# A change to a kernel

A Trainium2 kernel in raw Bass. Each change is traced through the code before it is run; then its result is given, and at the end why.

## The inputs

From the reference program:

~~~python
kernel_name = 'mk_adaln_d1_jaxref_r8_2598e1'
~~~

The reference program's inputs, by name, type and shape:

~~~text
L0_attn_x: float32 [16, 256, 256]
L0_attn_w0: float32 [2, 128, 128]
L0_attn_w1: float32 [2, 128, 128]
L0_attn_w2: float32 [2, 128, 128]
L0_attn_W_qkv: float32 [256, 768]
L0_attn_W_lr: float32 [256, 6]
L0_attn_b_lr: float32 [6]
L0_attn_W_proj: float32 [256, 256]
L0_attn_onorm_w: float32 [128]
L0_ffn_gate_w: float32 [64, 256]
L0_ffn_w_gate: float32 [64, 176, 256]
L0_ffn_w_up: float32 [64, 176, 256]
L0_ffn_w_down: float32 [64, 256, 176]
L0_ffn_sh_gate: float32 [352, 256]
L0_ffn_sh_up: float32 [352, 256]
L0_ffn_sh_down: float32 [256, 352]
L0_c: float32 [16, 256]
L0_wmod: float32 [256, 1536]
~~~

## The kernel

This version passes the check below. Parts that the changes do not touch are left out, as marked.

~~~python
from contextlib import ExitStack
import numpy as np
import concourse.bass as bass
from concourse import mybir
F32 = mybir.dt.float32
BF16 = mybir.dt.bfloat16
I32 = mybir.dt.int32
ACT = mybir.ActivationFunctionType
ALU = mybir.AluOpType
AX_X = mybir.AxisListType.X
P = 128
B, L, D = 16, 256, 256
H, HD = 2, 128
KD = D // P
N = B * L
UPB = L // P
NLR = 3 * H
CH = 64
NC = L // CH
BG = 4
NG = B // BG
E, TOPK = 64, 6
F, FS = 176, 352
CAP = 2 * ((N * TOPK + E - 1) // E)
CT = CAP // P
TT = N // P
RT = P // 2
NT = -(-((N * TOPK + E * (RT - 1)) // RT) // 16) * 8
WRING = 8
OB = 4
UP = 2 * F * KD
WROW = UP + 2 * D
FM = 112
# ... lines 34 to 36 left out
ROW = D + 8
ZR = CT // 2
ROWS_KEPT = 10
KEEP = -(-(CAP + BG * L) // P) * P
STRETCH = KEEP + P
BUF_ROWS = E * STRETCH + P
TILES_AHEAD = 8
XR = TT // 2
KS = -(-FS // P)
# ... lines 46 to 65 left out
    def __init__(self, sems, name, per, step=1, ahead=False):
# ... lines 67 to 87 left out
def make_identity(nc, pool, ident, done, value=1.0):
# ... lines 89 to 92 left out
def phase_qkv(nc, T, first, firstT, wproj, onorm, wgate):
    NX, NY = 5, 3
    NQ = 3 * D + NLR
    with ExitStack() as ctx:
        sems = ctx.enter_context(PhaseSems(nc))
        def sb(name, shape, dt=F32):
            return ctx.enter_context(nc.sbuf_tensor("q_" + name, shape, dt))
        def ps(name, shape, dt=F32):
            return ctx.enter_context(nc.psum_tensor("q_" + name, shape, dt))
        ident = sb("ident", [P, P])
# ... lines 103 to 115 left out
        hT = sb("hT", [P, 2, KD, UPB, P])
# ... lines 117 to 126 left out
        psH = ps("psH", [P, 2, KD, UPB, P])
# ... lines 128 to 139 left out
        block = ctx.enter_context(nc.Block(no_gpsimd_drain=True))
        xv = T["x"].rearrange("b (u p) d -> b p u d", p=P)
        steps = range(-1, B + 4)
        def real(b):
            return 0 <= b < B
        @block.sync
        def _(sp):
# ... lines 147 to 150 left out
            def store_kv(b):
                sp.wait_ge(scaled, (b + 1) * UPB)
                rows = slice(b * L, (b + 1) * L)
# ... lines 154 to 159 left out
            def load_first(n):
                dst, key = (first, "") if n < 6 else (firstT, "T")
# ... lines 162 to 217 left out
        def _(pe):
            def turn_h(b):
# ... lines 220 to 271 left out
        def _(act):
            def keep_h(b):
                act.wait_ge(turned_h, b + 1)
                if b >= 2:
                    act.wait_ge(made_q, (b - 1) * UPB)
                for k in range(KD):
                    act.activation(hT[:, b % 2, k, :, :].rearrange("p u t -> p (u t)"),
                                   psH[:, b % 2, k, :, :].rearrange("p u t -> p (u t)"), ACT.Identity,
                                   scale=modT[:, KD + k, b:b + 1], bias=modT[:, k, b:b + 1]).then_inc(kept_h, 1)
# ... lines 281 to 286 left out
            def silu(b, u):
                act.wait_ge(made_q, b * UPB + u + 1)
                if b >= NY:
                    act.wait_ge(kv_out[b % NY], 16 * (b // NY))
                    act.wait_ge(turned_y, (b - NY + 1) * UPB)
                act.activation(y[:, b % NY, u, :], psQ[:, u, 0:3 * D], ACT.Silu).then_inc(silu_d, 1)
# ... lines 293 to 456 left out
def phase_fast_weights(nc, T, z, key, keys, mask, run, identf, ones, low, rows, dest, first, firstT, wproj, onorm, wgate):
# ... lines 458 to 461 left out
    LOTS, Q = 3, 4
# ... lines 463 to 469 left out
    with ExitStack() as ctx:
        sems = ctx.enter_context(PhaseSems(nc))
        def sb(name, shape, dt=F32):
            return ctx.enter_context(nc.sbuf_tensor("f_" + name, shape, dt))
# ... lines 474 to 526 left out
        sd, sgd, usd, u2d, ppd, dgd, dhbd, hidd = (sig(n, 1) for n in (
            "s", "sg", "us", "u2", "pp", "dg", "dhb", "hid"))
        ghalf = sig("ghalf", LOTS)
        gps, xd, sqd, xtp, xtd = (sig(n, LOTS) for n in ("gps", "x", "sq", "xtp", "xt"))
# ... lines 531 to 554 left out
        block = ctx.enter_context(nc.Block(no_gpsimd_drain=True))
# ... lines 556 to 580 left out
        def _(sp):
            def load_kv(x, it):
# ... lines 583 to 588 left out
                if it or x:
                    for s2 in range(2):
                        rows = slice(CH * s2, CH * s2 + CH)
                        sp.dma_start(kv[rows, x, :], kvv[x, s2, g, c, :, :]).then_inc(k_in[x].sem, 16)
                        sp.dma_start(lr[rows, x, :], lrv[x, s2, g, c // 2, c % 2, :, :]).then_inc(k_in[x].sem, 16)
# ... lines 594 to 599 left out
            def load_x(i):
                g, c = i // (2 * NC), i // 2 % NC
                if i >= 4:
                    sp.wait_ge(x1_d, X1 * (i - 3))
                for s2 in range(2):
                    sp.dma_start(xin[CH * s2:CH * s2 + CH, i % 4, :], xv[i % 2, s2, g, c, :, :]).then_inc(x_in[i % 4], 16)
# ... lines 606 to 611 left out
            def store_x1(i):
                sp.wait_ge(x1_d, X1 * (i + 1))
                sp.dma_start(T["xh"][i // 2, :, i % 2, 0, :], x1[:, i % 4, :]).then_inc(x1_out[i % 4], 16)
            def store_h(i):
                sp.wait_ge(kept_x, i + 1)
                sp.dma_start(T["xh"][i // 2, :, i % 2, 1, :], h2T[:, i % 4, :, :].rearrange("p k t -> p (k t)")).then_inc(h_out[i % 4], 16)
            def fill(e):
                sp.dma_start(T["buf"][e * STRETCH:e * STRETCH + P, :], blank[:, 0, :]).then_inc(filled, 16)
# ... lines 620 to 625 left out
            sp.dma_start(T["buf"][E * STRETCH:E * STRETCH + P, :], blank[:, 0, :]).then_inc(filled, 16)
# ... lines 627 to 651 left out
        def _(pe):
            freed = [None, None]
            def spare_bank(b, sem, value):
                if freed[b] is not None:
                    pe.wait_ge(*freed[b])
                freed[b] = (sem, value)
# ... lines 658 to 681 left out
            def grad(x, m, b2, h):
                rows, cols = slice(CH * b2, CH * b2 + CH), slice(h * HD, (h + 1) * HD)
# ... lines 684 to 708 left out
            def turn(x, it, m, b):
                if it == 0:
                    pe.wait_ge(consts, 8)
                pe.wait_ge(xd[x].sem, xd[x].at(it, m + 1))
# ... lines 713 to 716 left out
            def row_sums(x, it):
                pe.wait_ge(xd[x].sem, xd[x].at(it, LOTS))
# ... lines 719 to 812 left out
            def turn_x(x, it, b):
# ... lines 814 to 844 left out
        def _(act):
            def copy(dst, src, done, scale=1.0):
                act.activation(dst, src, ACT.Copy, scale=scale).then_inc(done.sem, 1)
# ... lines 848 to 900 left out
            def o_keep(x, it, b):
# ... lines 902 to 905 left out
                act.activation(onT[:, x, :, :].rearrange("p k t -> p (k t)"), spare[:, b, 0:D], ACT.Copy).then_inc(kept_o, 1)
            def h_keep(x, it, b):
# ... lines 908 to 912 left out
                act.activation(h2T[:, i % 4, :, :].rearrange("p k t -> p (k t)"), spare[:, b, 0:D], ACT.Copy).then_inc(kept_x, 1)
            def l_keep(x, it, b):
# ... lines 915 to 923 left out
                lo, hi = (0 if i < TT else E), (2 * E if i else E)
                act.activation(lz[:, i % 2, lo:hi], spare[:, b, lo:hi], ACT.Copy).then_inc(kept_l, 1)
# ... lines 926 to 935 left out
        def _(v):
            v.memset(ones_b[:, :], 1.0).then_inc(consts, 1)
            v.memset(ones_f[:, :], 1.0).then_inc(consts, 1)
            def first_norms():
                for m in range(LOTS):
                    v.tensor_tensor(wsq[:, 0, m, :, :], firstT[:, m, :, :], firstT[:, m, :, :], ALU.mult).then_inc(firstsq, 1)
# ... lines 942 to 960 left out
            def gate(x, it):
                v.wait_ge(sd[x].sem, sd[x].at(it, 1))
                v.tensor_tensor(sg[:, x, :], prod[:, x, W0, 0:D], s[:, x, :], ALU.mult).then_inc(sgd[x].sem, 1)
            def slope(x, it):
                v.wait_ge(sgd[x].sem, sgd[x].at(it, 1))
# ... lines 966 to 979 left out
            def token_dhb(x, it):
                v.wait_ge(k_in[x].sem, k_in[x].at(it, 8))
                v.wait_ge(td[x].sem, td[x].at(it, 1))
                v.wait_ge(sgd[x].sem, sgd[x].at(it, 1))
                scaled(dhb, x, prod[:, x, W2, 0:D], 2, sg).then_inc(dhbd[x].sem, 1)
            def token_hid(x, it):
                v.wait_ge(k_in[x].sem, k_in[x].at(it, 8))
                v.wait_ge(tb[x].sem, tb[x].at(it, 1))
                v.wait_ge(sgd[x].sem, sgd[x].at(it, 1))
# ... lines 989 to 991 left out
            def squares(x, it, m):
                v.wait_ge(xd[x].sem, xd[x].at(it, m + 1))
# ... lines 994 to 1016 left out
            def update(x, it, m):
                v.wait_ge(t3p[x].sem, t3p[x].at(it, m + 1))
                v.tensor_tensor(WT[:, m, x, :, :], bank(x, m), weights(x, it)[1][m], ALU.add).then_inc(wud[x].sem, 1)
# ... lines 1020 to 1072 left out
            def pick(x, it):
# ... lines 1074 to 1089 left out
                v.tensor_scalar(mask[:, i, :], marked[:, x, 0:E], 1.5, None, ALU.is_gt).then_inc(pick_d, 1)
                v.wait_ge(pick_d, PICK * (i + 1) - 1)
                v.wait_ge(pick_d, PICK * (i))
                v.tensor_tensor(run[:, i + 1, :], run[:, i, :], mask[:, i, :], ALU.add).then_inc(pick_d, 1)
            def place(x, it):
# ... lines 1095 to 1099 left out
                v.tensor_tensor(key[:, i, :], key[:, i, :], mask[:, i, :], ALU.mult).then_inc(place_d, 1)
                v.wait_ge(place_d, PLACE * (i + 1) - 3)
                v.max(keys[:, i, :], key[:, i, :]).then_inc(place_d, 1)
                v.wait_ge(place_d, PLACE * (i + 1) - 2)
                v.tensor_scalar(dest[:, i, :], keys[:, i, :], -1.0, None, ALU.add).then_inc(place_d, 1)
                if i == 0:
                    v.wait_ge(w_scaled, KD + 1)
                v.tensor_tensor(rows[:, i % RR, D:ROW], keys[:, i, :], code[:, i, :], ALU.add).then_inc(place_d, 1)
# ... lines 1108 to 1114 left out
        def _(pool):
# ... lines 1116 to 1164 left out
            def send(x, it, part):
                lo, hi = quota[2 * it + x]
                parts = [lo + (hi - lo) * n // 6 for n in (0, 1, 5, 6)]
                for j in range(parts[part], parts[part + 1]):
# ... lines 1169 to 1174 left out
                    pool.indirect_dma_start(out=T["buf"], out_offset=bass.IndirectOffsetOnAxis(dest[:, i, k:k + 1], 0),
                                            in_=rows[:, i % RR, :], in_offset=None).then_inc(rows_out[i % RR // 2], 16)
# ... lines 1177 to 1194 left out
def load_expert(sp, T, wexp, ex, buf, done):
    up = wexp[:, :, 0:UP].rearrange("p b (k n) -> p b k n", k=KD)
    for c, key in enumerate(("wgT", "wuT")):
        sp.dma_start(up[:, bass.ds(buf, 1), :, c * F:(c + 1) * F].rearrange("p b k n -> p (b k) n"),
                     T[key].rearrange("e (k p) n -> e p k n", p=P)
                     [bass.ds(ex, 1), :, :, :].rearrange("e p k n -> (e p) k n")).then_inc(done, 16)
    sp.dma_start(wexp[:, bass.ds(buf, 1), UP:UP + D].rearrange("p b n -> p (b n)"),
                 T["wdT"][bass.ds(ex, 1), 0:P, :].rearrange("e p n -> (e p) n")).then_inc(done, 16)
    rest = T["wdT"][bass.ds(ex, 1), FM:F, :].rearrange("e p n -> (e p) n")
    for low in (0, P - RT):
        sp.dma_start(wexp[low:low + RT, bass.ds(buf, 1), UP + D:WROW].rearrange("p b n -> p (b n)"), rest).then_inc(done, 16)
def phase_route(nc, T, ident, z, mask, run, ones, low, valid, slot, beyond, need, first_row, freed, wexp, rows, dest, rows_out):
    TC = -(-NT // RT)
    NP = TC * RT
    with ExitStack() as ctx:
        sems = ctx.enter_context(PhaseSems(nc))
        sems.adopt(rows_out)
        def sb(name, shape, dt=F32):
            return ctx.enter_context(nc.sbuf_tensor("t_" + name, shape, dt))
# ... lines 1214 to 1246 left out
        s_pool, s_count, s_end, s_row, s_left, s_v, s_exp, s_rank, s_w, s_sent = (sems.take("t_" + n) for n in (
            "pool", "count", "end", "row", "left", "v", "exp", "rank", "w", "sent"))
        block = ctx.enter_context(nc.Block(no_gpsimd_drain=True))
        marks = {}
        @block.vector
        def _(v):
# ... lines 1253 to 1340 left out
            step(v.tensor_copy(need[:, :], psV[0:1, 3, 0:2 * NT]), "need")
# ... lines 1342 to 1347 left out
            for g in range(NG):
                v.wait_ge(s_rank, g + 1)
                step(v.tensor_scalar(valid[:, g * 2 * NC:(g + 1) * 2 * NC, :].rearrange("p (c x) e -> p x c e", x=2),
                                     psV[:, g, :].rearrange("p (x c e) -> p x c e", x=2, c=NC), float(CAP), None, ALU.is_lt))
            settle()
        @block.scalar
# ... lines 1354 to 1358 left out
        @block.sync
        def _(sp):
            for ex in range(FIRST):
                load_expert(sp, T, wexp, ex, ex, s_w)
            sp.wait_ge(s_w, 80 * FIRST)
        @block.tensor
        def _(pe):
# ... lines 1366 to 1385 left out
            for g in range(NG):
                if g == 2:
                    pe.wait_ge(s_v, marks["need"])
                for x in range(2):
                    dst = psV[:, g, x * NC * E:(x + 1) * NC * E].rearrange("p (c e) -> p c e", c=NC)
                    mine = mask[:, g * 2 * NC + x:g * 2 * NC + x + 2 * NC - 1:2, :]
                    pe.matmul(dst, early[:, :], mine, start=True, stop=False)
# ... lines 1393 to 1396 left out
        @block.gpsimd
        def _(pool):
            pool.iota(eidx[:, :], pattern=[[1, E]], base=0, channel_multiplier=0,
                      allow_small_or_imprecise_dtypes=True).then_inc(s_pool, 1)
            pool.iota(tcol[:, :], pattern=[[P, TC]], base=0, channel_multiplier=2,
                      allow_small_or_imprecise_dtypes=True).then_inc(s_pool, 1)
            pool.iota(lane[:, :], pattern=[[1, 2]], base=0, channel_multiplier=1,
                      allow_small_or_imprecise_dtypes=True).then_inc(s_pool, 1)
            for i in range(TT - LATE, TT):
                for k in range(TOPK):
                    pool.indirect_dma_start(out=T["buf"], out_offset=bass.IndirectOffsetOnAxis(dest[:, i, k:k + 1], 0),
                                            in_=rows[:, i % ROWS_KEPT, :], in_offset=None).then_inc(s_sent, 16)
# ... lines 1409 to 1418 stand in the diff
            return ctx.enter_context(nc.sbuf_tensor("e_" + name, shape, dt))
        def ps(name, shape, dt=F32):
            return ctx.enter_context(nc.psum_tensor("e_" + name, shape, dt))
        xg = [sb(f"xg{i}", [P, ROW]) for i in range(GB)]
        rank = sb("rank", [P, TOPK])
        ranked = sb("ranked", [P, 2, TOPK])
        mine = sb("mine", [P, 2])
# ... lines 1426 to 1443 stand in the diff
            "tot", "chosen", "sum", "den", "valid", "weight"))
        gi = [sems.take(f"e_gi{i}") for i in range(GB)]
        out = [sems.take(f"e_out{i}") for i in range(OB)]
        xp, xd, gup, sgd, hd, hp, htd, dp, eod = (sems.take("e_" + n) for n in (
            "xp", "x", "gup", "sg", "h", "hp", "ht", "dp", "eo"))
        weighed, next_in = sems.take("e_weighed"), sems.take("e_next_in")
        def numbers(engine, table, lo, hi, n):
            _, values = nc.values_load_multi_w_load_instructions(
                table[0:1, 2 * n:2 * n + 4], [engine], min_val=lo, max_val=hi, skip_runtime_bounds_check_because=IN_RANGE)
            return {n + i // 2: values[i // 2 * 2:i // 2 * 2 + 2] for i in (0, 2)}
        def thru(n):
            return TILES_AHEAD + 1 + n
        def real(n, lag):
            return 0 <= n - lag < NT
        @block.sync
        def _(sp):
            sp.sem_inc(ready, FIRST)
            for m in range(2, GB, 2):
                for i, starts in numbers(mybir.EngineType.SP, first_row, 0, E * STRETCH, m).items():
                    for h, at in enumerate(starts):
                        sp.dma_start(xg[i][h * RT:(h + 1) * RT, :], T["buf"][bass.ds(at, RT), :]).then_inc(gi[i], 16)
            for m in range(2):
                sp.wait_ge(gi[m], 32)
            for ex in range(FIRST, NB):
                load_expert(sp, T, wexp, ex, ex, w_in)
                sp.wait_ge(w_in, (ex - FIRST + 1) * 80)
                sp.sem_inc(ready, 1)
            def load_pair(q):
                sp.dma_start(xh[:, q, :, :, :].rearrange("p t a d -> p (t a d)"),
                             T["xh"][q, :, :, :, :].rearrange("p t a d -> p (t a d)")).then_inc(next_in, 16)
            PER = (E - NB) // (XR - 2)
            for q in range(XR - 2):
                with sp.Fori(NB + q * PER, NB + (q + 1) * PER) as ex:
                    sp.wait_ge(dp, sp.value_load(freed[0:1, bass.ds(ex, 1)], min_val=1, max_val=TILES_AHEAD + NT))
                    sp.sem_inc(carrier, 1)
                    load_expert(sp, T, wexp, ex, ex % NB, w_in)
# ... lines 1480 to 1482 left out
            for dst, src in ((wsh[:, :, 0:FS], T["sgT"]), (wsh[:, :, FS:], T["suT"]), (wdn[:, 0:KS - 1, :], T["sdT"][0:(KS - 1) * P, :])):
                sp.dma_start(dst, src.rearrange("(k p) n -> p k n", p=P)).then_inc(next_in, 16)
            sp.dma_start(wdn[0:TAIL, KS - 1, :], T["sdT"][(KS - 1) * P:FS, :]).then_inc(next_in, 16)
            for q in range(XR - 2, XR):
                load_pair(q)
        @block.gpsimd
        def _(pool):
            pool.iota(rank[:, :], pattern=[[1, TOPK]], base=1, channel_multiplier=0,
                      allow_small_or_imprecise_dtypes=True).then_inc(rank_d, 1)
            def has_come(m):
                pool.wait_ge(ready, pool.value_load(need[0:1, 2 * m + 1:2 * m + 2], min_val=1, max_val=E))
                pool.sem_inc(present, 1)
            for m in range(SEEN):
                has_come(m)
            for n in range(NT):
                if n + SEEN < NT:
                    has_come(n + SEEN)
                pool.wait_ge(goes_d, n + 1)
                pool.wait_ge(eod, thru(n))
                pool.sem_inc(carrier, 1)
                pool.indirect_dma_start(out=T["y"], out_offset=bass.IndirectOffsetOnAxis(goes[:, n:n + 1], 0),
                                        in_=eo[:, n % OB, :], in_offset=None,
                                        bounds_check=N * TOPK - 1, oob_is_err=False).then_inc(out[n % OB], 16)
        @block.tensor
        def _(pe):
            for s in (xp, gup, hp, dp):
                pe.sem_inc(s, TILES_AHEAD)
            at = {}
            def find(n):
                for m, (e1, _) in numbers(mybir.EngineType.PE, need, 1, E, n).items():
# ... lines 1513 to 1603 stand in the diff
                    load_x(m, h)
            find_experts(0)
            keep_up(0)
# ... lines 1607 to 1642 stand in the diff
                v.sem_inc(s, TILES_AHEAD)
            def weights(n):
                part, tiles = n // 4, slice(n % 4 * 8, n % 4 * 8 + 8)
                pt, wt = p[:, tiles, 0:E], mask[:, tiles, :]
                if part == 0:
                    v.tensor_reduce(tot[:, tiles], pt, AX_X, ALU.add).then_inc(tot_d, 1)
                elif part == 1:
                    v.wait_ge(tot_d, 4)
                    v.tensor_tensor(pt, pt, wt, ALU.mult).then_inc(chosen_d, 1)
                elif part == 2:
# ... lines 1653 to 1656 left out
                    v.scalar_tensor_tensor(out=den[:, :], in0=tot[:, :], scalar=1e-20, in1=den[:, :], op0=ALU.mult, op1=ALU.add).then_inc(den_d, 1)
                elif n == 13:
                    v.wait_ge(den_d, 1)
                    v.reciprocal(den[:, :], den[:, :]).then_inc(den_d, 1)
                elif part == 4:
                    v.wait_ge(den_d, 2)
                    v.tensor_tensor(pt, pt, valid[:, tiles, :], ALU.mult).then_inc(valid_d, 1)
                elif part == 5:
                    v.wait_ge(valid_d, n - 19)
# ... lines 1666 to 1676 stand in the diff
                    v.wait_ge(goes_d, n - 1)
                v.scalar_tensor_tensor(out=ranked[:, n % 2, :], in0=xg[n % GB][:, D:D + TOPK], scalar=slot[:, n:n + 1], in1=rank[:, :],
                                       op0=ALU.is_equal, op1=ALU.mult, accum_out=mine[:, n % 2:n % 2 + 1]).then_inc(mine_d, 1)
            def weigh(n):
                if n < WEIGHTS:
                    weights(n)
                if WEIGHTS <= n < WEIGHTS + TT * TOPK:
                    m = n - WEIGHTS
                    t, k = m // TOPK, m % TOPK
                    if m == 0:
                        v.wait_ge(weight_d, 4)
                    if m >= 2:
                        v.wait_ge(weighed, m - 1)
                    v.scalar_tensor_tensor(out=picked[:, m % 2, :], in0=key[:, t, :], scalar=keys[:, t, k:k + 1], in1=p[:, t, 0:E],
# ... lines 1691 to 1702 stand in the diff
                                ALU.add, ALU.max).then_inc(goes_d, 1)
# ... lines 1704 to 1735 stand in the diff
    GR = 5
    with ExitStack() as ctx:
        def sb(name, shape, dt=F32):
            return ctx.enter_context(nc.sbuf_tensor("c_" + name, shape, dt))
        def ps(name, shape, dt=F32):
            return ctx.enter_context(nc.psum_tensor("c_" + name, shape, dt))
        g = sb("g", [P, GR, TOPK, D])
        gb = sb("gb", [P, 2, 2, D])
# ... lines 1744 to 1749 left out
        psG = ps("psG", [P, 2, 512])
        psU = ps("psU", [P, 2, 512])
        psT = ps("psT", [P, 2, 512])
        psD = ps("psD", [P, 2, 512])
        made_gu, silu_d, hs_d, turned, kept, made_d, weighed, gate_d, summed = (sems.take("c_" + n) for n in (
            "gu", "silu", "hs", "turned", "kept", "made", "weighed", "gate", "summed"))
        g_in = [sems.take(f"c_g_in{i}") for i in range(GR)]
        gb_in = [sems.take(f"c_gb_in{i}") for i in range(4)]
        out = [sems.take(f"c_out{i}") for i in range(4)]
# ... lines 1759 to 1761 left out
        def halves():
            return ((0, slice(0, CH)), (1, slice(CH, P)))
        def real(t):
            return 0 <= t < TT
        @block.sync
        def _(sp):
            def load_gb(x, grp):
                if grp >= 2:
                    sp.wait_ge(gate_d, (grp - 1) * 2 * NC - 1 + x)
                for s2, rows in halves():
                    sp.dma_start(gb[rows, x, grp % 2, :], mv[x, s2, grp:grp + 1, 3, :].broadcast_to([CH, D])).then_inc(gb_in[2 * x + grp % 2], 16)
            def load(t):
# ... lines 1774 to 1776 left out
                for s2, rows in halves():
                    sp.dma_start(g[rows, t % GR, :, :].rearrange("p k d -> p (k d)"), yv[x, s2, grp, c, :, :]).then_inc(g_in[t % GR], 16)
                if t % (2 * NC) < 2:
                    load_gb(x, grp)
            for s in placed["out"]:
                sp.wait_ge(s, 16 * (NT // OB))
# ... lines 1783 to 1785 left out
                sp.wait_ge(out[i], 32 * (TT // 4))
        @block.tensor
        def _(pe):
            def gate_up(t):
                if t >= 2:
                    pe.wait_ge(hs_d, t - 1)
                for ps_, lo in ((psG, 0), (psU, FS)):
                    for k in range(KD):
                        mm = pe.matmul(ps_[:, t % 2, 0:FS], xh[:, t // 2, t % 2, 1, k * P:(k + 1) * P], wsh[:, k, lo:lo + FS], start=(k == 0), stop=(k == KD - 1))
                mm.then_inc(made_gu, 1)
            def turn(t):
                pe.wait_ge(hs_d, t + 1)
                if t >= 2:
                    pe.wait_ge(kept, t - 1)
                for k in range(KS):
                    n = P if k < KS - 1 else TAIL
                    mm = pe.transpose(psT[0:n, t % 2, k * P:(k + 1) * P], hs[:, t % 2, k * P:k * P + n], ident[:, :])
                mm.then_inc(turned, 1)
            def down(t):
                pe.wait_ge(kept, t + 1)
                if t == 0:
                    pe.wait_ge(*placed["eod"])
                if t >= 2:
                    pe.wait_ge(weighed, (t - 2) * TOPK + 1)
                for k in range(KS):
                    n = P if k < KS - 1 else TAIL
                    mm = pe.matmul(psD[:, t % 2, 0:D], hsT[0:n, t % 2, k, :], wdn[0:n, k, :], start=(k == 0), stop=(k == KS - 1))
                mm.then_inc(made_d, 1)
            pe.wait_ge(*placed["next_in"])
            for t in range(TT + 2):
                if real(t):
                    gate_up(t)
                if real(t - 2):
                    down(t - 2)
                if real(t - 1):
                    turn(t - 1)
        @block.scalar
        def _(act):
            def silu(t):
                act.wait_ge(made_gu, t + 1)
                if t >= 2:
                    act.wait_ge(hs_d, t - 1)
                act.activation(sg[:, t % 2, :], psG[:, t % 2, 0:FS], ACT.Silu).then_inc(silu_d, 1)
            def keep(t):
                act.wait_ge(turned, t + 1)
                if t >= 2:
                    act.wait_ge(made_d, t - 1)
                act.activation(hsT[:, t % 2, 0:KS - 1, :].rearrange("p k t -> p (k t)"), psT[:, t % 2, 0:(KS - 1) * P], ACT.Copy)
                act.activation(hsT[0:TAIL, t % 2, KS - 1, :], psT[0:TAIL, t % 2, (KS - 1) * P:KS * P], ACT.Copy).then_inc(kept, 1)
            def store(t):
                act.wait_ge(summed, t + 1)
                for s2, rows in halves():
                    act.dma_start(ov[t % 2, s2, t // (2 * NC), t // 2 % NC, :, :], y[rows, t % 4, :]).then_inc(out[t % 4], 16)
            for t in range(TT + 5):
                if real(t):
                    silu(t)
# ... lines 1842 to 1845 left out
        @block.vector
        def _(v):
            def hidden(t):
                v.wait_ge(silu_d, t + 1)
                if t >= 2:
                    v.wait_ge(turned, t - 1)
                v.tensor_tensor(hs[:, t % 2, :], psU[:, t % 2, 0:FS], sg[:, t % 2, :], ALU.mult).then_inc(hs_d, 1)
            def weigh(t, k):
                if k == 0:
                    v.wait_ge(made_d, t + 1)
                    v.wait_ge(g_in[t % GR], 32 * (t // GR + 1))
                    if t >= 3:
                        v.wait_ge(gate_d, t - 2)
                    before = psD[:, t % 2, 0:D]
                else:
                    v.wait_ge(weighed, t * TOPK + k)
                    before = acc[:, t % 3, k - 1, :]
                v.scalar_tensor_tensor(out=acc[:, t % 3, k, :], in0=g[:, t % GR, k, :], scalar=wk[:, k, t:t + 1], in1=before,
                                       op0=ALU.mult, op1=ALU.add).then_inc(weighed, 1)
            for t in range(TT + 2):
                if real(t):
                    hidden(t)
                if real(t - 2):
                    for k in range(TOPK):
                        weigh(t - 2, k)
        @block.gpsimd
        def _(pool):
            for t in range(TT):
# ... lines 1874 to 1882 left out
                pool.tensor_tensor(y[:, t % 4, :], gated[:, t % 2, :], xh[:, t // 2, t % 2, 0, :], ALU.add).then_inc(summed, 1)
SCRATCH_KIND = "Internal"
def scratch_shapes():
    return {"mod": (B, 4, D), "kv": (N, 2 * D), "lr": (P, TT, NLR), "qkvT": (3 * H, HD, N),
            "xh": (TT // 2, P, 2, 2, D), "buf": (BUF_ROWS, ROW), "y": (N * TOPK, D)}
def program(nc, T):
    with ExitStack() as ctx, ExitStack() as stack:
        def kept(name, shape, dt=F32):
            return ctx.enter_context(nc.sbuf_tensor(name, shape, dt))
        first = kept("first", [P, 3, 4, P])
        firstT = kept("firstT", [P, 3, 4, P])
# ... lines 1894 to 1896 left out
        phase_qkv(nc, T, first, firstT, wproj, onorm, wgate)
        z = kept("z", [P, TT, E + 2])
        key = kept("key", [P, TT, E])
        keys = kept("keys", [P, TT, 8])
        mask = kept("mask", [P, TT, E], BF16)
        run = kept("run", [P, TT + 1, E], BF16)
        ident = kept("ident", [P, P])
        ones = kept("ones", [P, P], BF16)
        low = kept("low", [P, P], BF16)
        rows = kept("rows", [P, ROWS_KEPT, ROW])
        dest = kept("dest", [P, TT, 8], I32)
        rows_out = phase_fast_weights(nc, T, z, key, keys, mask, run, ident, ones, low, rows, dest, first, firstT, wproj, onorm, wgate)
        valid = kept("valid", [P, TT, E], BF16)
        wk = kept("wk", [P, TOPK, TT])
        slot = kept("slot", [P, NT])
        beyond = kept("beyond", [P, NT])
        need = kept("need", [1, 2 * NT], I32)
        first_row = kept("first_row", [1, 2 * NT], I32)
        freed = kept("freed", [1, E], I32)
        wsh = kept("wsh", [P, KD, 2 * FS])
        wdn = kept("wdn", [P, KS, D])
        xh = kept("xh", [P, XR, 2, 2, D])
        eo = kept("eo", [P, OB, D])
        goes = kept("goes", [P, NT], I32)
        with nc.sbuf_tensor("wexp", [P, WRING, WROW], F32) as wexp:
            phase_route(nc, T, ident, z, mask, run, ones, low, valid, slot, beyond, need, first_row, freed, wexp, rows, dest, rows_out)
# ... lines 1923 to 1929 stand in the diff
        ("wqkv", "L0_attn_W_qkv", None), ("wlr", "L0_attn_W_lr", None), ("blr", "L0_attn_b_lr", None),
        ("wproj", "L0_attn_W_proj", None), ("onorm", "L0_attn_onorm_w", None),
        ("gateT", "L0_ffn_gate_w", (1, 0)), ("wgT", "L0_ffn_w_gate", (0, 2, 1)), ("wuT", "L0_ffn_w_up", (0, 2, 1)),
        ("wdT", "L0_ffn_w_down", (0, 2, 1)), ("sgT", "L0_ffn_sh_gate", (1, 0)), ("suT", "L0_ffn_sh_up", (1, 0)),
        ("sdT", "L0_ffn_sh_down", (1, 0)), ("cT", "L0_c", (1, 0)), ("wmod", "L0_wmod", None)]
def kernel(**inputs):
    import numpy as _np
    import concourse.bacc as _bacc
# ... lines 1938 to 1941 left out
    for key, name, perm in _INS:
        a = _np.asarray(inputs[name])
        a = _np.ascontiguousarray(a if perm is None else _np.transpose(a, perm))
        arrays[f"in_{key}"] = a
        tensors[key] = nc.dram_tensor(f"in_{key}", a.shape, _mybir.dt.from_np(a.dtype), kind="ExternalInput").ap()
    for key, shape in scratch_shapes().items():
        tensors[key] = nc.dram_tensor(f"scratch_{key}", shape, F32, kind=SCRATCH_KIND).ap()
    tensors["out"] = nc.dram_tensor("out_0_dram", (B, L, D), F32, kind="ExternalOutput").ap()
# ... lines 1950 to 1952 left out
~~~

## The check

Each version is built for the chip and then run in the instruction-level simulator with its race detector on. The run must end, and the outputs must be finite and agree with the reference within bounds. A version can fail by a data race, a semaphore race, a deadlock, NaN or inf, wrong values, a read of memory that it has not written, or a refusal by the build. The simulator fills memory that was never written with NaN and refuses most reads of bytes that still belong to an earlier tile.

## Change 1, to the kernel above

~~~diff
--- before.py
+++ after.py
@@ -1409,10 +1409,11 @@
             pool.wait_ge(s_sent, 16 * TOPK * LATE)
             for i in range(ROWS_KEPT // 2):
                 pool.wait_ge(rows_out[i], 16 * TOPK * len([j for j in range(TT - LATE) if j % ROWS_KEPT // 2 == i]))
-def phase_experts(nc, T, sems, block, ident, slot, beyond, need, first_row, freed, p, mask, valid, key, keys, wk, wexp, wsh, wdn, xh, eo, goes):
+def phase_experts(nc, T, sems, block, ident, slot, beyond, need, first_row, freed, p, mask, valid, key, keys, wk, wexp, wsh, wdn, xh, eo, goes, first, firstT, rows):
     NB = WRING
     GB = 8
-    SEEN = 6
+    SEEN = 8
+    QUAD = 4
     WEIGHTS = 28
     with ExitStack() as ctx:
         def sb(name, shape, dt=F32):
@@ -1426,18 +1427,35 @@
         tot = sb("tot", [P, TT])
         den = sb("den", [P, TT])
         xT = sb("xT", [P, 4, KD, P])
-        sgm = sb("sgm", [P, 2, F])
-        hh = sb("hh", [P, 2 * F + P - FM])
-        hT = sb("hT", [P, 2, 2, P])
+        sgm = sb("sgm", [P, QUAD, F])
+        hh = sb("hh", [P, 2, 2 * F + P - FM])
+        hT = sb("hT", [P, 2, 3, P])
         picked = sb("picked", [P, 2, E])
-        up2 = sb("up2", [P, 2, UP])
-        down2 = sb("down2", [P, 2, 2 * D])
-        rest = sb("rest", [P, D])
+        wide = [a[:, :, :, :].rearrange("p w q n -> p (w q n)")[:, h * UP:(h + 1) * UP] for a in (first, firstT) for h in range(2)]
+        spent = rows[:, :, :].rearrange("p r n -> p (r n)")
+        def up2(n, lo, hi):
+            return wide[n % QUAD][:, lo:hi]
+        def down2(n):
+            return spent[:, n % QUAD * 2 * D:(n % QUAD + 1) * 2 * D]
+        def rest(n):
+            at = QUAD * 2 * D + n % QUAD // 2 * D
+            return spent[:, at:at + D]
         ring = wexp[:, :, :].rearrange("p b n -> p (b n)")
         psX = ps("psX", [P, 2, 512])
-        psGU = ps("psGU", [P, 2, 512])
-        psH = ps("psH", [P, 2, 512])
+        psGU = ps("psGU", [P, 3, 512])
+        psH = ps("psH", [P, 512])
         psD = ps("psD", [P, 2, 512])
+        def x_cols(n):
+            return psX[:, n % QUAD // 2, n % 2 * D:(n % 2 + 1) * D]
+        def gu(n, part, lo, hi):
+            return psGU[part, n % 3, lo:hi]
+        def d_cols(n, part):
+            return psD[part, n % 2, n % QUAD // 2 * D:(n % QUAD // 2 + 1) * D]
+        def h_cols(n, lo, hi):
+            if n % QUAD < 2:
+                return psH[:, lo * P:hi * P].rearrange("p (k t) -> p k t", t=P)
+            return psGU[:, lo:hi, 2 * F:2 * F + P]
+        ALL, LOW, HIGH = slice(0, P), slice(0, RT), slice(RT, P)
         carrier, a_carrier, w_in, ready, present, up_kept, down_kept, rank_d, mine_d, goes_d = (sems.take("e_" + n) for n in (
             "carrier", "a_carrier", "w_in", "ready", "present", "up_kept", "down_kept", "rank", "mine", "goes"))
         tot_d, chosen_d, sum_d, den_d, valid_d, weight_d = (sems.take("e_" + n) for n in (
@@ -1513,91 +1531,90 @@
                     at[m] = pe.snap((e1 + (NB - 1)) % NB * WROW)
             def turn_x(n):
                 pe.wait_ge(gi[n % GB], n // GB * 32 + 32)
-                pe.wait_ge(xd, thru(n - 2))
+                pe.wait_ge(xd, thru(n - QUAD))
                 for k in range(KD):
-                    mm = pe.transpose(psX[:, n % 2, k * P:(k + 1) * P], xg[n % GB][:, k * P:(k + 1) * P], ident[:, :])
+                    mm = pe.transpose(x_cols(n)[:, k * P:(k + 1) * P], xg[n % GB][:, k * P:(k + 1) * P], ident[:, :])
                 mm.then_inc(xp, 1)
             def gate_up(n):
                 pe.wait_ge(up_kept, n + 1)
                 pe.wait_ge(xd, thru(n))
+                pe.wait_ge(hd, thru(n - 3))
                 for k in range(KD):
-                    pe.matmul(psGU[0:RT, n % 2, 0:2 * F], xT[:, n % 4, k, 0:RT], ring[:, bass.ds(at[n] + k * 2 * F, 2 * F)],
+                    pe.matmul(gu(n, LOW, 0, 2 * F), xT[:, n % 4, k, 0:RT], ring[:, bass.ds(at[n] + k * 2 * F, 2 * F)],
                               start=(k == 0), stop=(k == KD - 1))
-                    mm = pe.matmul(psGU[RT:P, n % 2, 0:2 * F], xT[:, n % 4, k, RT:P], up2[:, n % 2, k * 2 * F:(k + 1) * 2 * F],
+                    mm = pe.matmul(gu(n, HIGH, 0, 2 * F), xT[:, n % 4, k, RT:P], up2(n, k * 2 * F, (k + 1) * 2 * F),
                                    start=(k == 0), stop=(k == KD - 1))
                 mm.then_inc(gup, 1)
             def turn_h(n):
                 pe.wait_ge(hd, thru(n))
-                pe.wait_ge(htd, thru(n - 2))
+                pe.wait_ge(htd, thru(n - QUAD))
+                mine = hh[:, n % QUAD // 2, :]
                 if n % 2 == 0:
-                    pe.transpose(psH[:, 0, 0:P], hh[:, 0:P], ident[:, :]).then_inc(hp, 1)
+                    pe.transpose(h_cols(n, 0, 1)[:, 0, :], mine[:, 0:P], ident[:, :]).then_inc(hp, 1)
                 else:
-                    pe.transpose(psH[:, 1, 0:P], hh[:, 2 * F - FM:2 * F + P - FM], ident[:, :])
-                    pe.transpose(psH[:, 1, P:2 * P], hh[:, FM:2 * F - FM], ident[:, :]).then_inc(hp, 1)
+                    pe.transpose(h_cols(n, 1, 2)[:, 0, :], mine[:, 2 * F - FM:2 * F + P - FM], ident[:, :])
+                    pe.transpose(h_cols(n, 2, 3)[:, 0, :], mine[:, FM:2 * F - FM], ident[:, :]).then_inc(hp, 1)
             def down(n):
                 pe.wait_ge(htd, thru(n))
-                pe.wait_ge(eod, thru(n - 2))
+                pe.wait_ge(eod, thru(n - QUAD))
                 pe.wait_ge(down_kept, n + 1)
-                pe.matmul(psD[0:RT, n % 2, 0:D], hT[0:FM, n % 2, 0, 0:RT], ring[0:FM, bass.ds(at[n] + UP, D)], start=True, stop=False)
-                pe.matmul(psD[RT:P, n % 2, 0:D], hT[0:FM, n % 2, 0, RT:P], down2[0:FM, n % 2, 0:D], start=True, stop=False)
+                turned = hT[0:FM, n % QUAD // 2, n % 2, :]
+                pe.matmul(d_cols(n, LOW), turned[:, 0:RT], ring[0:FM, bass.ds(at[n] + UP, D)], start=True, stop=False)
+                pe.matmul(d_cols(n, HIGH), turned[:, RT:P], down2(n)[0:FM, 0:D], start=True, stop=False)
             def down_rest(n):
-                rows = slice(n % 2 * RT, n % 2 * RT + RT)
-                pe.matmul(psD[0:RT, n % 2, 0:D], hT[rows, 1, 1, 0:RT], rest[rows, :], start=False, stop=True)
-                pe.matmul(psD[RT:P, n % 2, 0:D], hT[rows, 1, 1, RT:P], down2[rows, n % 2, D:2 * D], start=False, stop=True).then_inc(dp, 1)
+                part = slice(n % 2 * RT, n % 2 * RT + RT)
+                turned = hT[part, n % QUAD // 2, 2, :]
+                pe.matmul(d_cols(n, LOW), turned[:, 0:RT], rest(n)[part, :], start=False, stop=True)
+                pe.matmul(d_cols(n, HIGH), turned[:, RT:P], down2(n)[part, D:2 * D], start=False, stop=True).then_inc(dp, 1)
                 del at[n]
             def each(stage, n):
-                for m in (n, n + 1):
+                for m in range(n, n + QUAD):
                     if 0 <= m < NT:
                         stage(m)
             each(turn_x, 0)
             find(0)
-            gate_up(0)
-            each(turn_x, 2)
             find(2)
-            gate_up(1)
-            each(turn_x, 4)
-            find(4)
-            each(turn_h, 0)
-            for n in range(2, NT + 2, 2):
+            for n in range(0, NT, QUAD):
                 each(gate_up, n)
-                each(down, n - 2)
-                each(down_rest, n - 2)
-                each(turn_x, n + 4)
-                if 0 <= n + 4 < NT:
-                    find(n + 4)
+                each(turn_x, n + QUAD)
+                if n + QUAD < NT:
+                    find(n + QUAD)
+                    find(n + QUAD + 2)
                 each(turn_h, n)
+                each(down, n)
+                each(down_rest, n)
         @block.scalar
         def _(act):
             for s in (xd, eod, sgd):
                 act.sem_inc(s, TILES_AHEAD)
             def silu(n):
                 act.wait_ge(gup, thru(n))
-                act.activation(sgm[:, n % 2, :], psGU[:, n % 2, 0:F], ACT.Silu).then_inc(sgd, 1)
+                act.activation(sgm[:, n % QUAD, :], gu(n, ALL, 0, F), ACT.Silu).then_inc(sgd, 1)
             def keep_x(n):
                 act.wait_ge(xp, thru(n))
-                act.activation(xT[:, n % 4, :, :].rearrange("p k t -> p (k t)"), psX[:, n % 2, 0:KD * P],
+                act.activation(xT[:, n % 4, :, :].rearrange("p k t -> p (k t)"), x_cols(n),
                                ACT.Copy).then_inc(xd, 1)
             def keep_out(n):
                 act.wait_ge(dp, thru(n))
                 if n >= OB:
                     act.wait_ge(out[n % OB], n // OB * 16)
-                act.activation(eo[:, n % OB, :], psD[:, n % 2, 0:D], ACT.Copy).then_inc(eod, 1)
-            rows, experts = {}, {}
+                act.activation(eo[:, n % OB, :], d_cols(n, ALL), ACT.Copy).then_inc(eod, 1)
+            starts, experts = {}, {}
             def find_rows(n):
-                rows.update(numbers(mybir.EngineType.Activation, first_row, 0, E * STRETCH, n))
+                starts.update(numbers(mybir.EngineType.Activation, first_row, 0, E * STRETCH, n))
             def find_experts(n):
                 experts.update(numbers(mybir.EngineType.Activation, need, 1, E, n))
             def load_x(m, h):
                 if m >= GB and h == 0:
                     act.wait_ge(goes_d, m - GB + 1)
                 act.sem_inc(a_carrier, 1)
-                at = rows[m][h]
+                at = starts[m][h]
                 act.dma_start(xg[m % GB][h * RT:(h + 1) * RT, :], T["buf"][bass.ds(at, RT), :]).then_inc(gi[m % GB], 16)
             def keep_up(n):
                 e1 = experts.pop(n)[1]
                 act.wait_ge(present, n + 1)
                 act.sem_inc(a_carrier, 1)
-                act.activation(up2[:, n % 2, :], ring[:, bass.ds((e1 + (NB - 1)) % NB * WROW, UP)], ACT.Copy).then_inc(up_kept, 1)
+                act.activation(up2(n, 0, UP), ring[:, bass.ds((e1 + (NB - 1)) % NB * WROW, UP)], ACT.Copy).then_inc(up_kept, 1)
             find_rows(0)
             for m in range(2):
                 for h in range(2):
@@ -1607,36 +1624,30 @@
             keep_x(0)
             keep_x(1)
             keep_up(1)
+            find_experts(2)
             keep_x(2)
             keep_x(3)
-            for n in range(0, NT + 2, 2):
+            keep_up(2)
+            keep_up(3)
+            for n in range(0, NT + QUAD, QUAD):
                 if real(n, -8):
                     find_rows(n + 8)
-                if n >= 0 and real(n, -2):
-                    find_experts(n + 2)
-                if real(n, 0):
-                    silu(n)
-                    if real(n, -2):
-                        keep_up(n + 2)
-                if real(n, -8):
-                    load_x(n + 8, 0)
-                if real(n, 0):
-                    silu(n + 1)
-                    if real(n, -2):
-                        keep_up(n + 3)
-                if real(n, -8):
-                    load_x(n + 8, 1)
-                if real(n, 2):
-                    keep_out(n - 2)
-                if real(n, -8):
-                    load_x(n + 9, 0)
-                if real(n, 2):
-                    keep_out(n - 1)
-                if real(n, -4):
-                    keep_x(n + 4)
-                    keep_x(n + 5)
-                if real(n, -8):
-                    load_x(n + 9, 1)
+                    find_rows(n + 10)
+                for m in range(n, n + QUAD):
+                    if real(m, 0):
+                        silu(m)
+                    if real(m, QUAD):
+                        keep_out(m - QUAD)
+                    if real(m, -8):
+                        load_x(m + 8, 0)
+                        load_x(m + 8, 1)
+                if real(n, -QUAD):
+                    for m in range(n + QUAD, n + 2 * QUAD):
+                        keep_x(m)
+                    for m in range(n + QUAD, n + 2 * QUAD, 2):
+                        find_experts(m)
+                        keep_up(m)
+                        keep_up(m + 1)
         @block.vector
         def _(v):
             for s in (hd, htd):
@@ -1666,11 +1677,9 @@
                     v.tensor_tensor(pt, pt, den[:, tiles].unsqueeze(2).broadcast_to([P, 8, E]), ALU.mult).then_inc(weight_d, 1)
             def keep_h(n):
                 v.wait_ge(hp, thru(n))
-                v.wait_ge(dp, thru(n - 2))
-                if n % 2 == 0:
-                    v.tensor_copy(hT[:, 0, 0, :], psH[:, 0, 0:P]).then_inc(htd, 1)
-                else:
-                    v.tensor_copy(hT[:, 1, :, :].rearrange("p k t -> p (k t)"), psH[:, 1, 0:2 * P]).then_inc(htd, 1)
+                v.wait_ge(dp, thru(n - QUAD + 1 - n % 2))
+                lo, hi = (0, 1) if n % 2 == 0 else (1, 3)
+                v.tensor_copy(hT[:, n % QUAD // 2, lo:hi, :], h_cols(n, lo, hi)).then_inc(htd, 1)
             def own(n):
                 v.wait_ge(gi[n % GB], n // GB * 32 + 32)
                 if n >= 2:
@@ -1691,12 +1700,13 @@
                                            op0=ALU.is_equal, op1=ALU.mult, accum_out=wk[:, k, t:t + 1]).then_inc(weighed, 1)
             def hidden(n):
                 v.wait_ge(sgd, thru(n))
-                v.wait_ge(hp, thru(n - 1 - n % 2))
+                v.wait_ge(hp, thru(n - QUAD + 1 - n % 2))
+                to, silu = hh[:, n % QUAD // 2, :], sgm[:, n % QUAD, :]
                 if n % 2 == 0:
-                    v.tensor_tensor(hh[:, 0:F], psGU[:, 0, F:2 * F], sgm[:, 0, :], ALU.mult).then_inc(hd, 1)
+                    v.tensor_tensor(to[:, 0:F], gu(n, ALL, F, 2 * F), silu, ALU.mult).then_inc(hd, 1)
                 else:
-                    v.tensor_tensor(hh[:, F:2 * F - FM], psGU[:, 1, F + FM:2 * F], sgm[:, 1, FM:F], ALU.mult)
-                    v.tensor_tensor(hh[:, 2 * F - FM:2 * F], psGU[:, 1, F:F + FM], sgm[:, 1, 0:FM], ALU.mult).then_inc(hd, 1)
+                    v.tensor_tensor(to[:, F:2 * F - FM], gu(n, ALL, F + FM, 2 * F), silu[:, FM:F], ALU.mult)
+                    v.tensor_tensor(to[:, 2 * F - FM:2 * F], gu(n, ALL, F, F + FM), silu[:, 0:FM], ALU.mult).then_inc(hd, 1)
             def leave(n):
                 v.wait_ge(mine_d, n + 1)
                 v.tensor_scalar(goes[:, n:n + 1], xg[n % GB][:, ROW - 1:ROW], mine[:, n % 2:n % 2 + 1], beyond[:, n:n + 1],
@@ -1704,32 +1714,30 @@
             experts = {}
             def keep_down(n):
                 v.wait_ge(up_kept, n + 1)
-                v.wait_ge(dp, thru(n - 2))
-                first, second = ((e1 + (NB - 1)) % NB * WROW + UP for e1 in experts.pop(n))
-                rows = slice(n % 2 * RT, n % 2 * RT + RT)
-                v.tensor_copy(down2[:, n % 2, :], ring[:, bass.ds(second, 2 * D)])
-                v.tensor_copy(rest[rows, :], ring[rows, bass.ds(first + D, D)]).then_inc(down_kept, 1)
-            v.memset(hh[:, 2 * F:2 * F + P - FM], 0.0)
+                v.wait_ge(dp, thru(n - QUAD))
+                one, two = ((e1 + (NB - 1)) % NB * WROW + UP for e1 in experts.pop(n))
+                part = slice(n % 2 * RT, n % 2 * RT + RT)
+                v.tensor_copy(down2(n), ring[:, bass.ds(two, 2 * D)])
+                v.tensor_copy(rest(n)[part, :], ring[part, bass.ds(one + D, D)]).then_inc(down_kept, 1)
+            v.memset(hh[:, :, 2 * F:2 * F + P - FM], 0.0)
             v.wait_ge(rank_d, 1)
-            for n in range(-4, NT + 2, 2):
-                if real(n, 2):
-                    keep_h(n - 2)
-                    keep_h(n - 1)
-                for m in (n, n + 1):
-                    if real(m, -4):
-                        own(m + 4)
+            for n in range(-QUAD, NT, QUAD):
+                if real(n, 0):
+                    for m in range(n, n + QUAD):
+                        hidden(m)
+                        if m % 2 == 0:
+                            experts.update(numbers(mybir.EngineType.DVE, need, 1, E, m))
+                        keep_down(m)
+                    for m in range(n, n + QUAD):
+                        keep_h(m)
+                for m in range(n, n + QUAD):
+                    if real(m, -QUAD):
+                        own(m + QUAD)
                     if real(m, 0):
                         weigh(m)
-                if real(n, 0):
-                    hidden(n)
-                for m in (n, n + 1):
-                    if real(m, -4):
-                        leave(m + 4)
-                if real(n, 0):
-                    hidden(n + 1)
-                    experts.update(numbers(mybir.EngineType.DVE, need, 1, E, n))
-                    keep_down(n)
-                    keep_down(n + 1)
+                for m in range(n, n + QUAD):
+                    if real(m, -QUAD):
+                        leave(m + QUAD)
             v.wait_ge(weighed, TT * TOPK)
     return {"out": out, "eod": (eod, thru(NT - 1)), "next_in": (next_in, 16 * (4 + XR))}
 def phase_combine(nc, T, sems, block, ident, wk, wsh, wdn, xh, placed):
@@ -1923,7 +1931,7 @@
             sems = stack.enter_context(PhaseSems(nc))
             block = stack.enter_context(nc.Block(no_gpsimd_drain=True))
             placed = phase_experts(nc, T, sems, block, ident, slot, beyond, need, first_row, freed, z, mask, valid, key, keys, wk, wexp, wsh, wdn,
-                                   xh, eo, goes)
+                                   xh, eo, goes, first, firstT, rows)
         phase_combine(nc, T, sems, block, ident, wk, wsh, wdn, xh, placed)
 _INS = [("x", "L0_attn_x", None), ("w0", "L0_attn_w0", None), ("w1", "L0_attn_w1", None), ("w2", "L0_attn_w2", None),
         ("w0T", "L0_attn_w0", (0, 2, 1)), ("w1T", "L0_attn_w1", (0, 2, 1)), ("w2T", "L0_attn_w2", (0, 2, 1)),
~~~

### Trace

1. Hunks in the diff's order.
- `phase_experts` gains `first`, `firstT` and `rows`; `SEEN` goes from 6 to 8; `QUAD = 4` is new.
- Buffers: `sgm` gets 4 slots, `hh` 2, `hT` [2, 3]. `up2` moves into `first`/`firstT`; `down2` and `rest` move into `rows`.
- PSUM: psX 2 banks, psGU 3, psH 1, psD 2. New column helpers are `x_cols`, `gu`, `d_cols`, `h_cols`.
- PE: waits move to n-QUAD; `gate_up` gains a wait on `hd`; the loop steps by four.
- ACT: slots, prologue and loop are regrouped by four; `rows` is renamed `starts`.
- DVE `keep_h`, `hidden`, `keep_down`: new slots and waits.
- DVE loop: trips of four, with four `own` calls before four `leave` calls.
- `program` passes the three extra tensors.

2. Sizes. NT: 24576 + 64·63 = 28608, divided by 64 is 447, divided by 16 and rounded up is 28, times 8 is 224. That is 56 whole trips of four. PSUM is 2+3+1+2 = 8 banks, which is exactly full. `h_cols` on psGU covers columns 352 to 480, inside 512.

3. Reused storage. UP = 2·176·2 = 704. `first` holds 3·4·128 = 1536 floats per partition, and two halves take 1408. `rows` holds 10·(256+8) = 2640; `down2` takes 4·512 = 2048 and `rest` reaches 2048+512 = 2560. All fit. `rows` is the source of scatters, and phase_route's pool ends with `pool.wait_ge(s_sent, 16 * TOPK * LATE)` and the `rows_out` waits, so those reads are over before this phase. Each new name is written by `keep_up` or `keep_down` before `gate_up` or `down` reads it, through `up_kept` and `down_kept`.

4. `hh` columns 352 to 368 in both slots: the memset now covers `hh[:, :, 2 * F:2 * F + P - FM]`, and it precedes `hidden` on DVE. PE's first use waits on `hd`, several DVE instructions later. Nothing is left unwritten there.

5. PE start. `turn_x(0)` to `turn_x(3)` wait `xd >= thru(n - 4)`, which is 5 to 8 against a preset of 8, so they pass. `gate_up(0)` to `gate_up(3)` wait `hd >= thru(n - 3)`: 6, 7 and 8 pass, and `gate_up(3)` needs 9, which is `hidden(0)`. DVE's `hidden(0)` needs only `sgd`, and ACT supplies that from `gate_up(0)`. This order is sound provided DVE gets as far as `hidden(0)`.

6. DVE first trip, n = -4. `real(-4, 0)` is false, so hidden, keep_down and keep_h are skipped. Then `for m in range(n, n + QUAD)` runs m = -4 to -1 with `real(m, -QUAD)` true, giving `own(0)`, `own(1)`, `own(2)`, `own(3)`. `real(m, 0)` is false, so `weigh` does not run. `leave(0)` to `leave(3)` stand in a second loop, after all four.

7. Can the four owns run in a row? `own(n)` waits on `gi`, then `if n >= 2:` does `v.wait_ge(goes_d, n - 1)`, protecting `ranked[:, n % 2, :]` and `mine[:, n % 2]`, which have two slots. `own(0)` and `own(1)` skip it. `own(2)` waits `goes_d >= 1`.

8. Who raises `goes_d`? The increment is in `leave`: `ALU.add, ALU.max).then_inc(goes_d, 1)`. Presets are PE's `(xp, gup, hp, dp)`, ACT's `(xd, eod, sgd)`, DVE's `(hd, htd)` and SP's `ready`. `goes_d` is in none. Pool only waits on it with n+1, and ACT only waits with m-GB+1, so its count has no offset. It stands at 0 when `own(2)` waits. `leave(0)` is later in DVE's own stream, and the Trainium skill's page on PSUM has the VectorE queue as strict FIFO, so nothing passes the wait.

9. Old order for comparison: pairs `own(0), own(1)`, then `leave(0), leave(1)`, then the next trip's `own(2)` with `goes_d` at 2. The old wait had its increment behind it; regrouping to four puts the increment in front of it. DVE stops for ever at `own(2)`.

10. The rest of the machine: `hidden(0)` never runs, `hd` stays at 8, and `gate_up(3)` waits for 9. Pool waits `goes_d >= 1`. ACT passes `silu(0)` to `silu(2)`, the loads of `xg` 8 and on wait for `goes_d >= 1`, and so ACT stops at `load_x(8, 0)`. No engine can break this.

11. Remaining places: psD. `each(down, n)` issues `down(0)` to `down(3)` with `start=True, stop=False`, then `each(down_rest, n)`. `d_cols(0)` is bank 0 columns 0 to 256 and `d_cols(2)` is bank 0 columns 256 to 512, on the same quadrants. The Trainium skill on PSUM says a first matmul clears the written bits of the whole bank in those quadrants. So `down(2)` clears tile 0's bits and `down_rest(0)` would overwrite the first 112 rows' sum. On a chip those would be wrong values, but only after DVE had moved.

12. psX: `turn_x(1)` writes bank 0 columns 256 to 512 with a wait on `xd` that `keep_x(0)` need not have met, while `keep_x(0)` may read columns 0 to 256 of the same bank. Likewise `turn_h(2)` writes psGU bank 0 while `silu(3)` or `hidden(3)` may read it. These are possible bank collisions; the psX one could occur before the stop, but it depends on timing.

13. `SEEN = 8`: `has_come(0..7)` needs the experts of the first eight tiles. Average load is 384 rows an expert, about three tiles, so the eight ring slots normally cover it. The routing data is not printed, so this stays open and minor.

14. Weighing: the stop at `own(2)` is certain on every schedule and comes in DVE's first trip. The psD clearing is certain but lies behind it, and the bank overlap is only possible. The forecast is a hang, with DVE waiting on `goes_d >= 1` ahead of its own `leave(0)`.

Verdict before the run: it deadlocks (chance of passing: 2 in 100).

### Result

The version failed with a data race.

~~~text
PsumBankConflict: PSUM bank conflict (core 0): PE WRITE(e_psX) and the earlier Activation READ(e_psX) both use PSUM bank 0, partitions 0-31, and nothing orders them: the earlier instruction is Activation instruction #1233 and engine PE is only synchronized with Activation instructions through #1227.
Prior Instruction I-34627 : ACT Activation wait:S[e_xp]>=9 out=[dt.float32@e_xT_set:[[1024, 128], [1, 256]]] in=[dt.float32@e_psX_set:[[1024, 128], [1, 256]], 0, 1, 0] func=ActivationFunctionType.Copy  update:S[e_x]++1
Current Instruction I-23820 :  PE Matmult wait:S[e_x]>=6 out=[dt.float32@e_psX_set+256:[[1024, 128], [1, 128]]] in=[dt.float32@ident_set:[[128, 128], [1, 128]], dt.float32@e_xg1_set:[[264, 128], [1, 128]]] start_tensor_calc=True stop_tensor_calc=True is_transpose=True tile_size=(128, 128) tile_position=(0, 0) 
~~~

## Trying a fix

Step 12 holds: the `e_psX` write at offset 256 waiting `S[e_x]>=6` is `turn_x(1)`; the Activation read waiting `S[e_xp]>=9` is `keep_x(0)`. Waits must cover bank sharers, also in psH, psD and psGU. Steps 7 and 11 hold too; both are mended.

~~~diff
--- before.py
+++ after.py
@@ -1532,5 +1532,5 @@
             def turn_x(n):
                 pe.wait_ge(gi[n % GB], n // GB * 32 + 32)
-                pe.wait_ge(xd, thru(n - QUAD))
+                pe.wait_ge(xd, thru((n - QUAD) | 1))
                 for k in range(KD):
                     mm = pe.transpose(x_cols(n)[:, k * P:(k + 1) * P], xg[n % GB][:, k * P:(k + 1) * P], ident[:, :])
@@ -1547,5 +1547,5 @@
                 mm.then_inc(gup, 1)
             def turn_h(n):
-                pe.wait_ge(hd, thru(n))
+                pe.wait_ge(hd, thru(n | 3 if n % QUAD >= 2 else n))
                 pe.wait_ge(htd, thru(n - QUAD))
                 mine = hh[:, n % QUAD // 2, :]
@@ -1557,5 +1557,5 @@
             def down(n):
                 pe.wait_ge(htd, thru(n))
-                pe.wait_ge(eod, thru(n - QUAD))
+                pe.wait_ge(eod, thru((n - QUAD) | 2))
                 pe.wait_ge(down_kept, n + 1)
                 turned = hT[0:FM, n % QUAD // 2, n % 2, :]
@@ -1582,6 +1582,8 @@
                     find(n + QUAD + 2)
                 each(turn_h, n)
-                each(down, n)
-                each(down_rest, n)
+                for m in range(n, n + QUAD, 2):
+                    for stage in (down, down_rest):
+                        stage(m)
+                        stage(m + 1)
         @block.scalar
         def _(act):
@@ -1592,9 +1594,9 @@
                 act.activation(sgm[:, n % QUAD, :], gu(n, ALL, 0, F), ACT.Silu).then_inc(sgd, 1)
             def keep_x(n):
-                act.wait_ge(xp, thru(n))
+                act.wait_ge(xp, thru(n | 1))
                 act.activation(xT[:, n % 4, :, :].rearrange("p k t -> p (k t)"), x_cols(n),
                                ACT.Copy).then_inc(xd, 1)
             def keep_out(n):
-                act.wait_ge(dp, thru(n))
+                act.wait_ge(dp, thru(n | 2))
                 if n >= OB:
                     act.wait_ge(out[n % OB], n // OB * 16)
@@ -1677,5 +1679,5 @@
                     v.tensor_tensor(pt, pt, den[:, tiles].unsqueeze(2).broadcast_to([P, 8, E]), ALU.mult).then_inc(weight_d, 1)
             def keep_h(n):
-                v.wait_ge(hp, thru(n))
+                v.wait_ge(hp, thru(n | 1))
                 v.wait_ge(dp, thru(n - QUAD + 1 - n % 2))
                 lo, hi = (0, 1) if n % 2 == 0 else (1, 3)
@@ -1736,5 +1738,4 @@
                     if real(m, 0):
                         weigh(m)
-                for m in range(n, n + QUAD):
                     if real(m, -QUAD):
                         leave(m + QUAD)
~~~

Each shared bank is now read only after both tiles are written and rewritten only after both are read. `leave` follows its own `own`, and each pair's sums close before the next `start=True` in psD. The wider waits point to work issued earlier on the other engines, so no cycle was found. The remaining risks are the enlarged `SEEN` against the undisclosed routing, and storage overlaps in left-out lines. Chance of passing: 76 in 100.

The patched version passed the check.

The run passed, so the pair in the message is now ordered: `keep_x(0)` waits for 10 on `xp` instead of 9, which counts `turn_x(1)`; no hunk was run alone, so the hang at `own(2)` and the cleared psD bits rest on the code, and the patched version was not run on a chip. The patch cures the fault and keeps groups of four and shared banks. It gives up overlap: `keep_out(0)` now waits for `down_rest(2)`, and `down(4)` for `keep_out(2)`. The sentence that each shared bank is read only after both tiles are written holds for psX, psH and psD but not for psGU: `silu(0)` and `hidden(0)` read its bank 0 before `gate_up(3)` writes it, and the waits on `hd` order these accesses.

## Why change 1 failed

The rule comes from the Trainium skill's page on PSUM: two different engines may not access one bank in the same 32-partition quadrant at once, even at disjoint columns. The check enforces it for accesses that nothing orders.

Before the change `psX[:, n % 2, ...]` gave neighbouring tiles separate banks, and the wait `thru(n - 2)` guarded reuse.

A chip is exposed too: the page reports an error, and mostly wrong data for the colliding reader, when the accesses overlap. Whether they overlap in time is not run. The `own(2)` deadlock would also stop a chip.

The trace in hindsight. Step 12 found the exact pair but wrote that it "depends on timing", and step 14 ranked it as "only possible". The check asks whether anything orders the pair. A wait for 6 against a preset of 8 does not, `keep_x(0)` counts only `turn_x(0)`, and the message says that nothing else orders them. Step 5 called the start "sound" from the same numbers without looking at banks.

The stop at `own(2)` on `goes_d >= 1` does follow from the code. The run ended on the bank conflict first, so no deadlock was reported; the patched version puts each `leave` after its own tile's `own` and before the next tile's `own`. Step 10 is wrong in detail: ACT stops after `silu(0)`, at `load_x(8, 0)`, before `silu(1)`.

Step 11's cleared bits follow from the PSUM page (not run). The patched version closes a pair's sums with `down_rest` before the next pair's `start=True`. Step 12's `turn_h(2)` overlap is removed by waiting for `hd` at `thru(n | 3)`.

To carry over. When a change packs two tiles into one PSUM bank, check that waits order one engine's access to the bank against a different engine's access for the other tile wherever both touch the same 32-partition quadrant, whatever the columns. An unordered pair of this kind counts for this check whatever the timing, and one early in the program can be reported before a certain deadlock.
